# A change to a kernel

A Trainium2 kernel in raw Bass. Each change is traced through the code before it is run; then its result is given, and at the end why.

## The inputs

From the reference program:

~~~python
kernel_name = 'mk_decoder_preln_d1_seqx_r8_9f9217'
~~~

The reference program's inputs, by name, type and shape:

~~~text
x: float32 [128, 64, 128]
ctx_1024: float32 [128, 64, 128]
mask_Bx1xSxS2_bf0: bool [128, 1, 64, 64]
L0_attn_qkv_w: float32 [384, 128]
L0_attn_qkv_b: float32 [384]
L0_attn_out_w: float32 [128, 128]
L0_attn_out_b: float32 [128]
L0_xattn_wq_w: float32 [128, 128]
L0_xattn_wq_b: float32 [128]
L0_xattn_wk_w: float32 [128, 128]
L0_xattn_wk_b: float32 [128]
L0_xattn_wv_w: float32 [128, 128]
L0_xattn_wv_b: float32 [128]
L0_xattn_wo_w: float32 [128, 128]
L0_xattn_wo_b: float32 [128]
L0_xattn_ln_g: float32 [128]
L0_xattn_ln_b: float32 [128]
L0_ffn_centroids: float32 [8, 128]
L0_ffn_ln_g: float32 [8, 128]
L0_ffn_ln_b: float32 [8, 128]
L0_ffn_w1: float32 [8, 512, 128]
L0_ffn_b1: float32 [8, 512]
L0_ffn_w2: float32 [8, 128, 512]
L0_ffn_b2: float32 [8, 128]
~~~

## The kernel

This version passes the check below. Parts that the changes do not touch are left out, as marked.

~~~python
from contextlib import ExitStack
import numpy as np
import concourse.bass as bass
from concourse import mybir
FP32 = mybir.dt.float32
F32R = mybir.dt.float32r
BF16 = mybir.dt.bfloat16
I32 = mybir.dt.int32
U32 = mybir.dt.uint32
ALU = mybir.AluOpType
ACT = mybir.ActivationFunctionType
AX = mybir.AxisListType
P = 128
D = 128
H, HD = 16, 8
SQ = 64
J = 2
TG = J * P
E, F = 8, 512
FC = F // P
EPS = 1e-5
NEG = -1.0e30
RB = 12
ROW = 136
C_M, C_V, C_RS, C_A, C_R, C_C, C_AL, C_ID = range(D, D + 8)
class Steps:
    def __init__(self, sem, names, total):
        self.sem, self.names, self.next, self.total = sem, names.split(), 0, total
    def at(self, n, name):
        if isinstance(n, int):
            n = min(n, self.total - 1)
        return n * len(self.names) + (self.names.index(name) + 1)
    def done(self, name):
        assert self.names[self.next] == name, (self.names[self.next], name)
        self.next = (self.next + 1) % len(self.names)
        return self.sem, 1
class Stage:
    def __init__(self, name, pieces, total, sem):
        self.piece = {}
        for p in pieces.split("|"):
            steps = Steps(sem(f"{name}_{p.split()[0]}"), p, total)
            self.piece.update({step: steps for step in p.split()})
    def done(self, name):
        return self.piece[name].done(name)
class Group:
    def __init__(self, c, it=None):
        self.c, self.it = c, it
        self.n = c if it is None else it * 2 + c
        self.half = c // 2 if it is None else it + c // 2
        self.par = c % 2
    def back(self, k):
        return Group(self.c - k, self.it)
    def within(self, total):
        return self.it is not None or 0 <= self.c < total
class Block:
    def __init__(self, c, it=None, step=0):
        self.c, self.it, self.step = c, it, step
        self.n = c if it is None else it * step + c
        self.half = c // 2 if it is None else it * (step // 2) + c // 2
        self.quarter = c // 4 if it is None else it * (step // 4) + c // 4
        self.turn = c // RB if it is None or step < RB else it * (step // RB) + c // RB
    def within(self, total):
        return self.it is not None or 0 <= self.c < total
    def on(self, k):
        return Block(self.c + k, self.it, self.step)
class Waits:
    passed = None
def wait_for(eng, sem, v, alone=False):
    if not isinstance(v, int):
        eng.wait_ge(sem, v)
        if alone or eng.engine in (mybir.EngineType.Pool, mybir.EngineType.SP):
            eng.sem_inc(Waits.passed, 1)
    elif v > 0:
        eng.wait_ge(sem, v)
def wait(eng, steps, n, name, alone=False):
    if isinstance(steps, Stage):
        steps = steps.piece[name]
    wait_for(eng, steps.sem, steps.at(n, name), alone)
def wait_dma(eng, sems, g, count=1):
    wait_for(eng, sems[g.par], (g.half + 1) * (16 * count))
def decoder_kernel(nc, x, ctx, mask, wself, wcross, bcol, brow, cent, w1t, lngb, b1c, w2t, b2r,
                   consts, negq, negk, padc, out):
    NB = x.shape[0]
    T = NB * SQ
    NT = T // P
    NG = NT // J
    CAP = T + P
    NBLK = NT + E - 1
# ... lines 89 to 95 left out
    rows = nc.dram_tensor("expert_rows", [E * CAP + P, ROW], FP32, kind="Internal").ap()
    es = ExitStack()
    with es:
        def sb(name, shape, dt=FP32):
            return es.enter_context(nc.sbuf_tensor(name, shape, dt))
        def two(name, shape, dt=FP32):
            return [sb(f"{name}_{i}", shape, dt) for i in range(2)]
        def sem(name):
            return es.enter_context(nc.semaphore(name))
        ws = sb("ws", [P, 6, D])
        WQP, WKP, WV, WO = (ws[:, i, :] for i in (1, 3, 4, 5))
        wcx = sb("wcx", [P, 4 * D + E])
        wc = wcx[:, 0:4 * D].rearrange("p (i d) -> p i d", i=4)
        WOX = wcx[:, 3 * D:4 * D + E]
# ... lines 110 to 232 left out
        used_0 = sb("used_0", [P, 1])
        cum = sb("cum", [P, E])
        geb = sb("geb", [P, NBLK, E])
        gnb = sb("gnb", [P, NBLK, E])
        bex = sb("bex", [P, NBLK])
        bst = sb("bst", [P, NBLK])
        bti = sb("bti", [P, 2, NBLK], I32)
        pri = sb("pri", [P, E], I32)
        padt = sb("padt", [P, ROW])
        rb = [sb(f"rb{i}", [P, ROW]) for i in range(RB)]
        tok_i = sb("tok_i", [P, NT], I32)
        xh = two("xh", [P, D])
        bs = [sb(f"bs{i}", [P, D]) for i in range(RB)]
        xhT = two("xhT", [P, P])
        w1b = two("w1b", [P, F])
        hT = two("hT", [P, FC, P])
        yb = two("yb", [P, D])
        yo = [sb(f"yo{i}", [P, D]) for i in range(4)]
        quad = es.enter_context(nc.psum_tensor("quad", [P, 4, 512], FP32))
        side = es.enter_context(nc.psum_tensor("side", [P, 4, 512], FP32))
        bank = [quad[:, i, :] for i in range(4)] + [side[:, i, :] for i in range(4)]
        M = bank[0:2]
        YB = bank[4:6]
        HT = [bank[2:4], bank[6:8]]
        def XT(b):
            return bank[0] if b.c < SHARED else bank[b.c % 2]
        def stage_steps(name, pieces):
            return Stage(name, pieces, NG, sem)
        pe_f = stage_steps("pe_front", "xT | QK | V")
        pe_s = stage_steps("pe_scores_for_max", "s0 s1 s2 s3 | m")
        pe_a = stage_steps("pe_attention", "s0 s1 s2 s3 | p0 | p1")
        pe_t = stage_steps("pe_cross", "cT | out | KV | xT | gram | Q2 | A | o2")
        pe_r = stage_steps("pe_route", "rank")
        ac_l = stage_steps("act_norm_x", "n")
        ac_f = stage_steps("act_front", "xT | V0 V1 | hi")
        ac_a = stage_steps("act_exp", "e0 | e1")
        ac_t = stage_steps("act_cross", "cT | kv | n | xT | Q2 | A | s0 s1")
        ac_r = stage_steps("act_route", "id | ea al1 | neg | ab")
        ac_v = stage_steps("act_variances", "eL | eT nT | eU | eR eR2")
        dv_l = stage_steps("dve_norm_x", "b0 b1 a0 a1")
        dv_f = stage_steps("dve_front", "q1 q2 k1 k2 | sh")
        dv_s = stage_steps("dve_maxima", "m0 | m1")
        ac_s = stage_steps("act_maxima", "x")
        dv_a = stage_steps("dve_attention", "ot | rd | tr")
        dv_t = stage_steps("dve_cross", "x1 | b0 b1 a0 a1 | mt | y1")
        dv_r = stage_steps("dve_route", "w0 w1 | b0 b1 a0 a1 | af | g | i0 i1 | f | o | al | tot | pr | sl | si")
        po_l = stage_steps("pool_norm_x", "pow")
        po_f = stage_steps("pool_front", "qk | lo")
        po_a = stage_steps("pool_attention", "n0 n1")
        po_t = stage_steps("pool_cross", "pow mr | x1b | std pow2 | zg")
        po_r = stage_steps("pool_route", "pow | R mr | z")
        d_x = [sem(f"dma_x{i}") for i in range(2)]
        d_xr = [sem(f"dma_x_again{i}") for i in range(2)]
        d_c = [sem(f"dma_ctx{i}") for i in range(2)]
        d_by = [sem(f"dma_by_head{i}") for i in range(2)]
        d_s = [sem(f"dma_scatter{i}") for i in range(2)]
        d_ident = sem("dma_identity")
        d_wself = sem("dma_self_weights")
        d_rope = sem("dma_rotation")
        d_const = sem("dma_constants")
        d_bias = sem("dma_biases_and_cross_weights")
        d_late = sem("dma_late_constants")
        d_mask = sem("dma_mask")
        d_weights = sem("dma_ffn_weights")
        d_pad = sem("dma_pad_rows")
        s_vec = sem("setup_vector")
        s_pe = sem("setup_tensor")
        s_centre = sem("setup_centred_weights")
        s_tab = sem("block_table")
        s_part = sem("setup_output_bias")
        s_kv = sem("setup_key_value_bias")
        s_mean = sem("setup_row_means")
        s_gain = sem("setup_routing_weights")
        s_turn = sem("setup_turned_weights")
        s_clear = sem("setup_cleared_heads")
        s_masks = sem("setup_scalar_masks")
        s_pads = sem("pad_rows_known")
        s_padt = sem("pad_row_numbers")
        s_zero = sem("setup_vector_zeros")
        s_pool = sem("setup_pool")
        s_mask = sem("setup_mask")
        s_chain = sem("block_table_chain")
        s_early = sem("early_block_table_chain")
        d_rb = [sem(f"dma_rows{i}") for i in range(RB)]
        d_o = [sem(f"dma_out{i}") for i in range(4)]
        ffn = {k: Steps(sem(f"ffn_{k}"), k, NBLK) for k in
               ("pe_xT", "pe_h", "pe_y", "act_xT", "act_w1", "act_relu", "dve_xh", "dve_relu",
                "dve_yb", "dve_yo", "act_base")}
        Waits.passed = sem("waits_passed")
        def wait_b(eng, kind, n):
            wait(eng, ffn[kind], n, kind)
        def wait_rows(eng, b):
            wait_for(eng, d_rb[b.c % RB], (b.turn + 1) * 16)
        def wait_out(eng, b):
            wait_for(eng, d_o[b.c % 4], b.quarter * 16)
        block = es.enter_context(nc.Block())
        DEPTH = 8
        FIRST, TOTAL = DEPTH + 2, NG + DEPTH
        SHARED = 28
        def stage(g, back, op, *args):
            if g.back(back).within(NG):
                op(g.back(back), *args)
        def rounds(one, count, early=None):
            for i in range(count):
                one(Group(i))
                if early:
                    early(i)
        BANK = {
            "max_scores0": bank[0],
            "max_scores1": bank[1],
            "max_scores2": bank[2],
            "max_scores3": bank[3],
            "ctx_turned": bank[4],
            "x_turned": bank[5],
            "values": bank[7],
            "x1_turned": bank[6],
            "cross_keys_values": bank[4],
            "ranks": bank[6],
            "queries_keys": bank[5],
            "cross_queries": bank[7],
            "max_rows": bank[6],
            "scores0": bank[0],
            "scores1": bank[1],
            "scores2": bank[2],
            "scores3": bank[3],
            "projected": bank[4],
            "attended": bank[7],
            "values_keys0": bank[5],
            "values_keys1": bank[6],
            "cross_output": bank[4],
            "weighted": bank[7],
        }
        MOVED = {"ranks": NG - 3, "projected": NG - 1, "attended": NG - 2, "x1_turned": NG - 2,
                 "cross_queries": NG - 2, "cross_output": NG - 2}
        def at(use, g):
            return bank[1] if use in MOVED and g.n >= MOVED[use] else BANK[use]
        N_CONST, N_BIAS, N_LATE, N_WEIGHTS, N_ROPE = 3, 10, 4, 2 * E, 10
        LOAD_AT, WEIGHTS_AT = 4, 10
        KV_READY, OUT_READY, KV_WHOLE, OUT_WHOLE = 8, 9, 3, 4
        CT = 2
        SETUP = bank[4]
        EARLY_AT = (NG - 5, NG - 2, NG - 1, NG, NG + 1, NG + 2)
        def first(eng, g, sem_, count):
            if g.n == 0:
                eng.wait_ge(sem_, count)
        @block.sync
        def _(sp):
            i1 = 4 * SQ + D + P
            def late_loads(i):
                if i == 0:
                    for dst, src in ((cf[:, i1:cf.shape[1]], consts[:, i1:cf.shape[1]]), (nqf[:, :], negq),
                                     (nkf[:, :], negk)):
                        sp.dma_start(dst, src).then_inc(d_const, 16)
                if i == 1:
                    for dst, src in ((br[:, :, :].rearrange("p a d -> p (a d)"), brow.partition_broadcast(P)),
                                     (wc, wcross), (cT, cent),
                                     *[(ln_c[:, r:r + 1], brow[(r + 1) * D:(r + 2) * D].rearrange("(d o) -> d o", o=1))
                                       for r in range(3)]):
                        sp.dma_start(dst, src).then_inc(d_bias, 16)
                    for q in range(4):
                        sp.dma_start(wop[32 * q:32 * q + 32, :],
                                     wself.rearrange("(r i d) a n -> i a r d n", r=4, i=4)[q, 5, :, :, :]
                                     ).then_inc(d_bias, 16)
                k = i - LOAD_AT
                if k == 0:
                    sp.dma_start(mk[:, :, :], m_rows).then_inc(d_mask, 16)
                    for dst, src in ((gb[:, :, :], lngb), (b1[:, :, :], b1c), (padt[:, :], padc)):
                        sp.dma_start(dst, src).then_inc(d_late, 16)
                    sp.dma_start(b2[:, :, :].rearrange("p e d -> p (e d)"),
                                 b2r.partition_broadcast(P)).then_inc(d_late, 16)
                k = i - WEIGHTS_AT
                if 0 <= k < 2 * E:
                    part = slice(k // 2, k // 2 + 1)
                    if k % 2 == 0:
                        sp.dma_start(w1[:, part, :], w1t[:, part, :]).then_inc(d_weights, 16)
                    else:
                        sp.dma_start(w2[:, part, :, :], w2t[:, part, :, :]).then_inc(d_weights, 16)
            def load_x(g):
                wait(sp, ac_l, g.n - 2, "n")
                sp.dma_start(xin[g.par][:, :, :],
                             x_rows[bass.ds(g.n * TG, TG), :].rearrange("(j p) d -> p j d", j=J)
                             ).then_inc(d_x[g.par], 16)
            def load_again(g):
                wait(sp, dv_t, g.n - 2, "x1")
                sp.dma_start(xr[g.par][:, :, :],
                             x_rows[bass.ds(g.n * TG, TG), :].rearrange("(j p) d -> p j d", j=J)
                             ).then_inc(d_xr[g.par], 16)
            def load_ctx(g):
                wait(sp, pe_t, g.n - 2, "cT")
                sp.dma_start(cin[g.par][:, :, :],
                             c_rows[bass.ds(g.n * TG, TG), :].rearrange("(j p) d -> p j d", j=J)
                             ).then_inc(d_c[g.par], 16)
            def by_head(g):
                first(sp, g, s_clear, 2)
                wait(sp, pe_s, g.n - 2, "s3")
                wait(sp, pe_a, g.n - 2, "s3")
                wait(sp, po_f, g.n, "qk")
                for i in range(4):
                    sp.dma_start(ex[g.par][i:P:4, i, :, :], qk[g.par][i:P:4, :, :]).then_inc(d_by[g.par], 16)
            def one(g):
                stage(g, 4, load_again)
                stage(g, 0, load_x)
                stage(g, 1, by_head)
                stage(g, 0, load_ctx)
            rounds(one, NG + 4, early=late_loads)
            sp.wait_ge(s_padt, 1)
            sp.dma_start(rows[E * CAP:E * CAP + P, :], padt[:, :]).then_inc(d_pad, 16)
            def fetch(b):
                if b.c >= RB:
                    wait_out(sp, b.on(4 - RB))
                wait_b(sp, "dve_yo", b.n - RB)
                at = nc.sync.value_load(bti[0:1, 1, bass.ds(b.n, 1)], min_val=0, max_val=E * CAP)
                sp.dma_start(rb[b.c % RB][:, :], rows[bass.ds(at, P), :]).then_inc(d_rb[b.c % RB], 16)
            sp.wait_ge(s_tab, 1)
            sp.wait_ge(d_s[0], 16 * J * ((GT + 1) // 2))
            sp.wait_ge(d_s[1], 16 * J * (GT // 2))
            for c in range(NB1 - 4):
                fetch(Block(c))
            sp.wait_ge(s_pads, 1)
            for e in range(E):
                at = nc.sync.value_load(pri[0:1, e:e + 1], min_val=0, max_val=(e + 1) * CAP - P)
                sp.dma_start(rows[bass.ds(at, P), :], padt[:, :]).then_inc(d_pad, 16)
            for c in range(NB1 - 4, NB1):
                fetch(Block(c))
            sp.wait_ge(d_pad, 16 * (E + 1))
            sp.wait_ge(s_tab, 2)
            sp.wait_ge(d_s[0], 16 * J * ((NG + 1) // 2))
            sp.wait_ge(d_s[1], 16 * J * (NG // 2))
            for c in range(NB1, NBLK):
                fetch(Block(c))
            for i in range(4):
                sp.wait_ge(d_o[i], 16 * ((NBLK - i + 3) // 4))
        @block.tensor
        def _(pe):
            mm, tr = nc.tensor.matmul, nc.tensor.transpose
            pe.wait_ge(d_wself, 16)
            pe.wait_ge(s_pool, 1)
            mm(M[0][:, 0:3 * D].rearrange("p (a d) -> p a d", d=D), mean_m[:, :], ws[:, 0:5:2, :], start=True, stop=True
               ).then_inc(s_pe, 1)
            pe.wait_ge(d_ident, 16)
            BEFORE = {
                "max_scores0": [(ac_a, "e0", -1), (dv_s, "m0", -1)],
                "max_scores1": [(ac_a, "e0", -1), (dv_s, "m0", -1)],
                "max_scores2": [(ac_a, "e1", -1), (dv_s, "m1", -1)],
                "max_scores3": [(ac_a, "e1", -1), (dv_s, "m1", -1)],
                "ctx_turned": [(dv_t, "y1", -3), (dv_t, "x1", -2), (ac_t, "kv", -1), (ac_t, "cT", -1)],
                "x_turned": [(dv_t, "mt", -3), (dv_f, "k2", -1), (ac_f, "xT", -1)],
                "values": [(dv_a, "ot", -2), (ac_t, "A", -4), (ac_t, "Q2", -4), (ac_f, "V1", -1)],
                "x1_turned": [(dv_t, "mt", 1), (ac_s, "x", 1), (dv_r, "tot", -3), (ac_t, "xT", -1)],
                "cross_keys_values": [(ac_t, "cT", 0), (dv_t, "y1", -3), (dv_t, "x1", -2), (ac_t, "kv", -1)],
                "ranks": [(ac_t, "xT", 2), (dv_t, "mt", 3), (ac_s, "x", 3), (dv_r, "tot", -1)],
                "queries_keys": [(ac_f, "xT", 0), (dv_t, "mt", -3), (dv_f, "k2", -1)],
                "cross_queries": [(ac_f, "V1", 3), (dv_a, "ot", 1), (ac_t, "A", -1), (ac_t, "Q2", -1)],
                "max_rows": [(dv_r, "tot", -4), (ac_t, "xT", -2), (dv_t, "mt", -1), (ac_s, "x", -1)],
                "scores0": [(dv_s, "m0", 0), (ac_a, "e0", -1)],
                "scores1": [(dv_s, "m0", 0), (ac_a, "e0", -1)],
                "scores2": [(dv_s, "m1", 0), (ac_a, "e1", -1)],
                "scores3": [(dv_s, "m1", 0), (ac_a, "e1", -1)],
                "projected": [(ac_t, "kv", 1), (ac_t, "cT", 1), (dv_t, "y1", -2), (dv_t, "x1", -1)],
                "attended": [(ac_t, "Q2", 0), (ac_f, "V1", 3), (dv_a, "ot", 1), (ac_t, "A", -1)],
                "values_keys0": [(dv_f, "k2", 2), (ac_f, "xT", 2), (dv_t, "mt", -1)],
                "values_keys1": [(ac_s, "x", 0), (dv_r, "tot", -4), (ac_t, "xT", -2), (dv_t, "mt", -1)],
                "cross_output": [(dv_t, "x1", 1), (ac_t, "kv", 2), (ac_t, "cT", 2), (dv_t, "y1", -1)],
                "weighted": [(ac_t, "A", -2), (ac_t, "Q2", -2), (ac_f, "V1", 1), (dv_a, "ot", -1)],
            }
            DRAIN = {
                ("x1_turned", -2): (ac_a, "e0", -1),
                ("cross_queries", -2): (ac_t, "xT", -2),
                ("attended", -2): (ac_t, "Q2", -2),
                ("cross_output", -2): (ac_t, "A", -2),
                ("projected", -1): (dv_t, "y1", -2),
                ("ranks", -3): (dv_t, "x1", -1),
                ("x1_turned", -1): (dv_r, "tot", -3),
                ("cross_queries", -1): (ac_t, "xT", -1),
                ("attended", -1): (ac_t, "Q2", -1),
                ("cross_output", -1): (ac_t, "A", -1),
                ("ranks", -2): (dv_t, "y1", -1),
                ("ranks", -1): (dv_r, "tot", -2),
            }
            setup = {"bank": None}
            def free(g, use):
                if (use, g.n - NG) in DRAIN:
                    stage, name, n = DRAIN[use, g.n - NG]
                    wait(pe, stage, NG + n, name)
                    return
                if setup["bank"] is not None and BANK[use] is setup["bank"]:
                    pe.wait_ge(s_part, 1)
                    setup["bank"] = None
                for stage, name, ahead in BEFORE[use] if g.n < FIRST or g.n >= NG - FIRST else BEFORE[use][:1]:
                    wait(pe, stage, g.n + ahead, name)
            def constants():
                pe.wait_ge(d_bias, 16 * N_BIAS)
                pe.wait_ge(s_masks, 1)
                to = SETUP
                mm(to[:, 0:D], bvx[:, :], WO, start=True, stop=True)
                mm(to[:, D:2 * D], mean_m[:, :], wc[:, 0, :], start=True, stop=True)
                mm(to[:, 2 * D:2 * D + E], mean_m[:, :], cT, start=True, stop=True).then_inc(s_pe, 1)
                setup["bank"] = to
            def x_turned(g):
                wait(pe, ac_l, g.n, "n")
                free(g, "x_turned")
                for j in range(J):
                    last = tr(BANK["x_turned"][:, j * P:(j + 1) * P], xn[g.par][:, j, :], identf)
                last.then_inc(*pe_f.done("xT"))
            def queries_keys(g):
                first(pe, g, s_centre, 1)
                wait(pe, ac_f, g.n, "xT")
                free(g, "queries_keys")
                for i, w in enumerate((WQP, WKP)):
                    last = mm(BANK["queries_keys"][:, i * TG:(i + 1) * TG], w, xT[g.par][:, :], start=True, stop=True)
                last.then_inc(*pe_f.done("QK"))
                if g.n == 1:
                    constants()
            def values(g):
                first(pe, g, s_centre, 1)
                wait(pe, ac_f, g.n, "xT")
                free(g, "values")
                for j in range(J):
                    last = mm(BANK["values"][:, j * D:(j + 1) * D], xT[g.par][:, j * P:(j + 1) * P], WV,
                              start=True, stop=True)
                last.then_inc(*pe_f.done("V"))
            def max_scores(g):
                first(pe, g, s_zero, 4)
                first(pe, g, s_masks, 1)
                for r_ in range(4):
                    free(g, f"max_scores{r_}")
                for h_ in range(2):
                    for r_ in range(4):
                        strip = slice(32 * r_, 32 * r_ + 32)
                        mm(quad[:, r_, :].rearrange("p (x k) -> p x k", k=SQ)[:, :, 32 * h_:32 * h_ + 32],
                           row_q[strip, h_, :, :].rearrange("p b q -> p (b q)"),
                           late_k[strip, :].unsqueeze(1).broadcast_to((32, 4 * J, 32)),
                           start=h_ == 0, stop=False, tile_position=(32 * r_, 0))
                wait_dma(pe, d_by, g, 4)
                for j in range(J):
                    for b in range(2):
                        own = slice((2 * j + b) * SQ, (2 * j + b + 1) * SQ)
                        for r_ in range(4):
                            strip = slice(32 * r_, 32 * r_ + 32)
                            last = mm(quad[64 * b:64 * b + 64, r_, 256 * j:256 * j + 256],
                                      qk[g.par][strip, 0, own], ex[g.par][strip, :, 1, own],
                                      start=False, stop=j == J - 1, tile_position=(32 * r_, 64 * b))
                            if j == J - 1 and b == 1:
                                last.then_inc(*pe_s.done(f"s{r_}"))
            def max_rows(g):
                first(pe, g, s_zero, 4)
                wait(pe, ac_f, g.n, "hi")
                wait(pe, po_f, g.n, "lo")
                free(g, "max_rows")
                for j in range(J):
                    for b in range(2):
                        last = mm(BANK["max_rows"][:, j * SQ:(j + 1) * SQ],
                                  mt[g.par][:, b, j, :, :].rearrange("p r c -> p (r c)"),
                                  ident_b[:, 64 * b:64 * b + 64], start=j == 0 and b == 0, stop=j == J - 1 and b == 1)
                last.then_inc(*pe_s.done("m"))
            def scores(g):
                first(pe, g, s_vec, 1)
                first(pe, g, s_masks, 1)
                for r_ in range(4):
                    free(g, f"scores{r_}")
                wait_dma(pe, d_by, g, 4)
                for j in range(J):
                    for b in range(2):
                        own = slice((2 * j + b) * SQ, (2 * j + b + 1) * SQ)
                        for r_ in range(4):
                            strip = slice(32 * r_, 32 * r_ + 32)
                            mm(quad[64 * b:64 * b + 64, r_, 256 * j:256 * j + 256],
                               qk[g.par][strip, 1, own], ex[g.par][strip, :, 0, own],
                               start=j == 0, stop=False, tile_position=(32 * r_, 64 * b))
                for h_ in range(2):
                    for r_ in range(4):
                        strip = slice(32 * r_, 32 * r_ + 32)
                        mm(quad[:, r_, :].rearrange("p (x q) -> p x q", q=SQ)[:, :, 32 * h_:32 * h_ + 32],
                           row_kk[strip, h_, :, :].rearrange("p b k -> p (b k)"),
                           early_q[strip, :].unsqueeze(1).broadcast_to((32, 4 * J, 32)),
                           start=False, stop=False, tile_position=(32 * r_, 0))
                wait(pe, ac_s, g.n, "x")
                for i in range(4):
                    for r_ in range(4):
                        strip = slice(32 * r_, 32 * r_ + 32)
                        last = mm(quad[:, r_, :].rearrange("p (j i q) -> p j i q", j=J, i=4)[:, :, i, :],
                                  pick[strip, i, :, :].rearrange("p b k -> p (b k)"),
                                  shift[g.par][strip, :].rearrange("p (j q) -> p j q", j=J),
                                  start=False, stop=i == 3, tile_position=(32 * r_, 0))
                        if i == 3:
                            last.then_inc(*pe_a.done(f"s{r_}"))
            def weighted(g, h_):
                wait(pe, ac_a, g.n, f"e{h_}")
                if h_ == 0:
                    wait(pe, ac_f, g.n, "V1")
                    free(g, "weighted")
                to = BANK["weighted"].rearrange("p (j a r q) -> p j a r q", j=J, a=2, r=4)
                for r_ in (2 * h_, 2 * h_ + 1):
                    for j in range(J):
                        for i in range(4):
                            last = mm(to[32 * i:32 * i + 32, j, :, r_, :], vau[g.par][:, j, 4 * r_ + i, :],
                                      prob[g.par][:, r_, (4 * j + i) * SQ:(4 * j + i + 1) * SQ],
                                      start=True, stop=True, tile_position=(0, 32 * i))
                last.then_inc(*pe_a.done(f"p{h_}"))
            def ctx_turned(g):
                wait_dma(pe, d_c, g)
                free(g, "ctx_turned")
                if g.n == CT:
                    pe.wait_ge(s_gain, 3)
# ... lines 637 to 658 left out
            def x1_turned(g):
                wait(pe, ac_t, g.n, "n")
                free(g, "x1_turned")
                if g.n == 0:
                    wait(pe, ac_t, CT, "cT")
                    mm(at("x1_turned", g)[:, TG:TG + E], woT[:, :], gc[:, 0:E], start=True, stop=True)
                for j in range(J):
                    last = tr(at("x1_turned", g)[:, j * P:(j + 1) * P], xn1[g.par][:, j, 0:D], identf)
                last.then_inc(*pe_t.done("xT"))
# ... lines 668 to 683 left out
            def cross_queries(g):
                first(pe, g, s_part, 1)
                wait(pe, ac_t, g.n, "xT")
                free(g, "cross_queries")
                mm(at("cross_queries", g)[:, 0:TG], wc[:, 0, :], xT1[g.par][:, :], start=True, stop=True
                   ).then_inc(*pe_t.done("Q2"))
# ... lines 690 to 714 left out
            def cross_output(g):
                free(g, "cross_output")
                W = D + 3 * E
# ... lines 718 to 744 left out
            def one(g):
                stage(g, 4, max_scores)
                stage(g, 4, ctx_turned)
                stage(g, 2, x_turned)
                stage(g, 3, values)
                stage(g, 6, x1_turned)
                stage(g, 4, cross_keys_values)
                stage(g, 8, ranks)
                stage(g, 2, queries_keys)
                stage(g, 6, cross_queries)
                stage(g, 4, max_rows)
                stage(g, 4, scores)
                stage(g, 5, projected)
                stage(g, 6, attended)
                stage(g, 4, values_keys)
                stage(g, 6, cross_output)
                stage(g, 4, weighted, 0)
                stage(g, 4, weighted, 1)
            def expert(b):
                if b.c == NB1:
                    pe.wait_ge(s_tab, 2)
                return nc.tensor.value_load(bti[0:1, 0, bass.ds(b.n, 1)], min_val=0, max_val=E - 1)
            def transposed(b):
                if b.c == 0:
                    wait(pe, ac_a, NG - 1, "e0")
                if 0 < b.c <= SHARED:
                    wait_b(pe, "act_xT", b.n - 1)
                if b.c == SHARED + 1:
                    wait(pe, dv_r, NG - 1, "tot")
                wait_b(pe, "dve_xh", b.n)
                tr(XT(b)[:, 0:P], xh[b.c % 2][:, :], identf).then_inc(*ffn["pe_xT"].done("pe_xT"))
# ... lines 776 to 862 left out
            def norm_x(g):
                wait(ac, pe_f, g.n - 2, "xT")
                wait(ac, po_l, g.n, "pow")
                for j in range(J):
                    last = act(xn[g.par][:, j, :], xin[g.par][:, j, :], ACT.Copy, scale=rs["L"][g.par][:, j:j + 1])
                last.then_inc(*ac_l.done("n"))
            def x_turned(g):
                wait(ac, pe_f, g.n - 2, "QK")
                wait(ac, pe_f, g.n - 2, "V")
                wait(ac, pe_f, g.n, "xT")
                cp(xT[g.par][:, :], BANK["x_turned"][:, 0:TG]).then_inc(*ac_f.done("xT"))
                if g.n == 1:
                    masks()
            def values(g):
                first(ac, g, s_pool, 2)
                wait(ac, pe_a, g.n - 2, "p1")
                wait(ac, pe_f, g.n, "V")
                for b in range(2):
                    cp(vau[g.par][64 * b:64 * b + 64, :, :, 16 * b:16 * b + HD],
                       BANK["values"][64 * b:64 * b + 64, 0:TG].rearrange("p (j h d) -> p j h d", j=J, h=H)
                       ).then_inc(*ac_f.done(f"V{b}"))
            def max_by_head(g):
                wait(ac, pe_a, g.n - 2, "s3")
                wait(ac, pe_s, g.n, "m")
                cp(shift[g.par][:, :], BANK["max_rows"][:, 0:J * SQ]).then_inc(*ac_s.done("x"))
# ... lines 888 to 897 left out
            def exp(g, h_):
                wait(ac, pe_a, g.n - 2, f"p{h_}")
                wait(ac, pe_a, g.n, f"s{2 * h_ + 1}")
                act(prob[g.par][:, 2 * h_:2 * h_ + 2, :], quad[:, 2 * h_:2 * h_ + 2, :], ACT.Exp
                    ).then_inc(*ac_a.done(f"e{h_}"))
            def ctx_turned(g):
                wait(ac, pe_t, g.n - 2, "KV")
                wait(ac, pe_t, g.n, "cT")
                if g.n == CT:
                    cp(woT[:, :], BANK["ctx_turned"][:, TG:TG + P])
                    act(kr, BANK["ctx_turned"][:, TG + P:TG + P + 3 * E], ACT.Copy, scale=float(D)
                        ).then_inc(s_turn, 1)
                cp(cxT[g.par][:, :], BANK["ctx_turned"][:, 0:TG]).then_inc(*ac_t.done("cT"))
            def cross_keys_values(g):
                wait(ac, pe_t, g.n - 2, "gram")
                wait(ac, pe_t, g.n, "KV")
                cp(kv2[g.par][:, :, :, :].rearrange("p j a d -> p (j a d)"), BANK["cross_keys_values"][:, :]
                   ).then_inc(*ac_t.done("kv"))
            def norm_x1(g):
                wait(ac, pe_t, g.n - 2, "xT")
                wait(ac, dv_t, g.n - 2, "y1")
                wait(ac, po_t, g.n, "mr")
                for j in range(J):
                    last = act(xn1[g.par][:, j, 0:D], x1[g.par][:, j, :], ACT.Identity, scale=rs["T"][g.par][:, j:j + 1],
                               bias=mr[g.par][:, j:j + 1])
                last.then_inc(*ac_t.done("n"))
            def x1_turned(g):
                wait(ac, pe_t, g.n - 2, "o2")
                wait(ac, pe_t, g.n, "xT")
                if g.n == 0:
                    cp(wcx[:, 4 * D:4 * D + E], at("x1_turned", g)[:, TG:TG + E])
                cp(xT1[g.par][:, :], at("x1_turned", g)[:, 0:TG]).then_inc(*ac_t.done("xT"))
            def cross_queries(g):
                wait(ac, pe_t, g.n - 2, "A")
                wait(ac, pe_t, g.n, "Q2")
                act(q2[g.par][:, :], at("cross_queries", g)[:, 0:TG], ACT.Identity, bias=bc[:, 4:5]
                    ).then_inc(*ac_t.done("Q2"))
            def attended(g):
                wait(ac, pe_t, g.n - 2, "o2")
                wait(ac, pe_t, g.n, "A")
                cp(av[g.par][:, :], at("attended", g)[:, 0:TG]).then_inc(*ac_t.done("A"))
            def squares(g):
                wait(ac, dv_t, g.n, "y1")
                for j in range(J):
                    act(ysq[j][:, :], y1[g.par][:, j, 0:D], ACT.Square, accum_out=ss[g.par][:, j:j + 1]
                        ).then_inc(*ac_t.done(f"s{j}"))
                wait(ac, po_t, g.n - 2, "pow2")
                wait(ac, ac_t, g.n, "s1")
                act(ve["U"][g.par][:, :], ss[g.par][:, :], ACT.Copy, scale=1.0 / D, bias=EPS
                    ).then_inc(*ac_v.done("eU"))
            def var_x(g):
                wait(ac, po_l, g.n - 2, "pow")
                wait(ac, dv_l, g.n, "a1")
                act(ve["L"][g.par][:, :], mv["L"][g.par][:, :, 1], ACT.Copy, bias=EPS).then_inc(*ac_v.done("eL"))
            def var_x1(g):
                wait(ac, po_t, g.n - 2, "std")
                wait(ac, po_t, g.n - 2, "mr")
                wait(ac, dv_t, g.n, "a1")
                act(ve["T"][g.par][:, :], mv["T"][g.par][:, :, 1], ACT.Copy, bias=EPS).then_inc(*ac_v.done("eT"))
                act(ng[g.par][:, :], mv["T"][g.par][:, :, 0], ACT.Copy, scale=-1.0).then_inc(*ac_v.done("nT"))
            def var_x2(g):
                wait(ac, po_r, g.n - 2, "pow")
                wait(ac, dv_r, g.n, "a1")
                act(ve2[g.par][:, :, 0], pay[g.par][:, :, C_V], ACT.Copy, bias=EPS).then_inc(*ac_v.done("eR"))
                act(ve2[g.par][:, :, 1], pay[g.par][:, :, C_V], ACT.Copy, scale=1.0 + EPS, bias=EPS * EPS
                    ).then_inc(*ac_v.done("eR2"))
# ... lines 964 to 972 left out
            def token_ids(g):
                first(ac, g, s_pool, 2)
                first(ac, g, s_vec, 1)
                wait_dma(ac, d_s, g.back(2), J)
                cp(pay[g.par][:, :, C_ID].bitcast(I32), tok_i[:, g.n * J:(g.n + 1) * J]).then_inc(*ac_r.done("id"))
            def exp_affinity(g):
                wait(ac, dv_r, g.n - 2, "al")
                wait(ac, po_r, g.n, "z")
                act(ea[g.par][:, :], zn[g.par][:, :], ACT.Exp, scale=-1.0).then_inc(*ac_r.done("ea"))
                wait(ac, ac_r, g.n, "ea")
                act(ea1[g.par][:, :], ea[g.par][:, :], ACT.Copy, bias=1.0).then_inc(*ac_r.done("al1"))
                wait(ac, po_r, g.n, "mr")
                act(pay[g.par][:, :, C_C], pay[g.par][:, :, C_C], ACT.Copy, scale=-1.0).then_inc(*ac_r.done("neg"))
            def turned(b, e):
                wait_b(ac, "pe_xT", b.n)
                act(xhT[b.c % 2][:, :], XT(b)[:, 0:P], ACT.Identity, scale=gb[:, 0, bass.ds(e, 1)],
                    bias=gb[:, 1, bass.ds(e, 1)]).then_inc(*ffn["act_xT"].done("act_xT"))
            def relu(b, e):
                u = b.c % 2
                wait_b(ac, "pe_h", b.n)
                for c in range(2):
                    last = act(hT[u][:, c, :], HT[u][0][:, c * P:(c + 1) * P], ACT.Relu,
                               bias=b1[:, bass.ds(e, 1), c])
                last.then_inc(*ffn["act_relu"].done("act_relu"))
            def expert(b):
                if b.c == NB1:
                    ac.wait_ge(s_tab, 2)
                return nc.scalar.value_load(bti[0:1, 0, bass.ds(b.n, 1)], min_val=0, max_val=E - 1)
            def stage_w1(b, e):
                u = b.c % 2
                cp(w1b[u][:, :], w1[:, bass.ds(e, 1), :].rearrange("p e f -> p (e f)")
                   ).then_inc(*ffn["act_w1"].done("act_w1"))
            def base(b):
                q = b.c % RB
                wait_rows(ac, b)
                wait_b(ac, "dve_yo", b.n - RB)
                act(bs[q][:, :], rb[q][:, 0:D], ACT.Identity, scale=rb[q][:, C_R:C_R + 1],
                    bias=rb[q][:, C_C:C_C + 1]).then_inc(*ffn["act_base"].done("act_base"))
            def first_two(b):
                ac.wait_ge(d_late, 16 * N_LATE)
                ac.wait_ge(d_weights, 16 * N_WEIGHTS)
                ac.wait_ge(s_tab, 1)
                e0, e1 = expert(b), expert(b.on(1))
                stage_w1(b, e0)
                stage_w1(b.on(1), e1)
                return e0, e1
            def one(g):
                stage(g, 5, var_x1)
                stage(g, 1, norm_x)
                stage(g, 6, squares)
                stage(g, 5, norm_x1)
                stage(g, 3, ctx_turned)
                stage(g, 1, x_turned)
                stage(g, 7, exp_affinity)
                stage(g, 5, x1_turned)
                stage(g, 2, values)
                stage(g, 3, max_high)
                stage(g, 6, scaled_scores)
                stage(g, 6, token_ids)
                stage(g, 5, cross_queries)
                stage(g, 3, max_by_head)
                stage(g, 6, var_x2)
                stage(g, 3, cross_keys_values)
                stage(g, 3, exp, 0)
                stage(g, 0, var_x)
                stage(g, 5, attended)
                stage(g, 3, exp, 1)
# ... lines 1040 to 1053 left out
            def step(b, e0, last):
                e2 = expert(b.on(2)) if b.c + 2 < last else None
                relu(b, e0)
                base(b)
                if e2 is not None:
                    stage_w1(b.on(2), e2)
                    turned(b.on(2), e2)
                return e2
# ... lines 1062 to 1109 left out
            def stats(stage, g, src, dst, key, b, a):
                for j in range(J):
                    v.bn_stats(stat[key][g.par][:, j, :], src(j)).then_inc(*stage.done(f"{b}{j}"))
                for j in range(J):
                    wait(dv, stage, g.n, f"{b}{j}")
                    v.bn_aggr(dst(j), stat[key][g.par][:, j, :]).then_inc(*stage.done(f"{a}{j}"))
# ... lines 1116 to 1164 left out
            def key_value_bias(second):
                in_parts(br[:, 4:6, :].rearrange("p a d -> p (a d)"), bkv[:, :], 0, s_kv, second)
# ... lines 1167 to 1187 left out
            def output_bias(second):
                dv.wait_ge(s_part, 1)
                dv.wait_ge(s_turn, 1)
                in_parts(orow[:, :], bo[:, :], 1, s_part, second)
            def bias_parts(i):
                if i in (5, 6):
                    key_value_bias(i == 6)
                if i in (7, 8):
                    output_bias(i == 8)
# ... lines 1197 to 1220 left out
            def partners(g):
                wait(dv, po_f, g.n - 2, "qk")
                wait(dv, dv_f, g.n, "k2")
                v.stream_shuffle(t3[g.par][:, :, :].rearrange("p a t -> p (a t)"),
                                 t2[g.par][:, :, :].rearrange("p a t -> p (a t)"),
                                 [p ^ 16 for p in range(32)]).then_inc(*dv_f.done("sh"))
                if g.n == 1:
                    centred()
# ... lines 1229 to 1237 left out
            def weighted_turned(g):
                wait(dv, po_a, g.n - 2, "n1")
                wait(dv, pe_a, g.n, "p1")
                v.transpose(ot[g.par][:, :, :, :, :].rearrange("p j x b t -> p (j x b t)"),
                            BANK["weighted"]).then_inc(*dv_a.done("ot"))
            def inverse(g):
                wait(dv, po_a, g.n - 2, "n1")
                wait(dv, dv_a, g.n, "ot")
                v.reciprocal(rd[g.par][:, :, :, :], ot[g.par][:, :, :, :, HD]).then_inc(*dv_a.done("rd"))
            def turned_back(g):
                wait(dv, pe_t, g.n - 2, "out")
                wait(dv, po_a, g.n, "n1")
                v.transpose(ont[g.par][:, :, :, :, :].rearrange("p j b a q -> p (j b a q)"),
                            on[g.par][:, :, :, :, :].rearrange("p j b x d -> p (j b x d)")
                            ).then_inc(*dv_a.done("tr"))
            def x1_sum(g):
                wait_dma(dv, d_xr, g)
                wait(dv, dv_r, g.n - 2, "w1")
                wait(dv, dv_t, g.n - 2, "a1")
                wait(dv, pe_t, g.n, "out")
                v.tensor_tensor(x1[g.par][:, :, :].rearrange("p j d -> p (j d)"), at("projected", g)[:, 0:TG],
                                xr[g.par][:, :, :].rearrange("p j d -> p (j d)"), ALU.add
                                ).then_inc(*dv_t.done("x1"))
            def stats_x1(g):
                wait(dv, dv_t, g.n, "x1")
                wait(dv, ac_v, g.n - 2, "nT")
                stats(dv_t, g, lambda j: x1[g.par][:, j, :], lambda j: mv["T"][g.par][:, j, :], "T", "b", "a")
            def own_head(g):
                wait(dv, pe_t, g.n - 2, "A")
                wait(dv, pe_t, g.n, "gram")
                v.tensor_tensor(mt2[g.par][:, :, :, :],
                                side[:, 1:1 + 2, 0:J * SQ].rearrange("p b (j d) -> p b j d", d=SQ),
                                headmask64[:, :].unsqueeze(1).unsqueeze(1).broadcast_to((P, 2, J, SQ)), ALU.mult
                                ).then_inc(*dv_t.done("mt"))
# ... lines 1272 to 1282 left out
            def x2_sum(g):
                wait(dv, po_t, g.n, "x1b")
                wait(dv, po_t, g.n, "zg")
                wait(dv, po_t, g.n, "pow2")
                wait_dma(dv, d_s, g.back(2), J)
                for j in range(J):
                    v.scalar_tensor_tensor(pay[g.par][:, j, 0:D], yg[g.par][:, j, :], sc[g.par][:, j, 0:1],
                                           x1[g.par][:, j, :], ALU.mult, ALU.add).then_inc(*dv_r.done(f"w{j}"))
            def stats_x2(g):
                wait(dv, dv_r, g.n, "w1")
                stats(dv_r, g, lambda j: pay[g.par][:, j, 0:D], lambda j: pay[g.par][:, j, C_M:C_V + 1],
                      "R", "b", "a")
            def affinities(g):
                wait(dv, ac_r, g.n, "ab")
                wait(dv, dv_r, g.n - 2, "i1")
                v.tensor_reduce(af[g.par][:, :, :],
                                y1[g.par][:, :, D:D + 3 * E].rearrange("p j (a e) -> p j e a", e=E), AX.X, ALU.add).then_inc(*dv_r.done("af"))
            def largest(g):
                wait(dv, po_r, g.n - 2, "z")
                wait(dv, dv_r, g.n - 2, "i1")
                wait(dv, dv_r, g.n, "af")
                v.tensor_reduce(best[g.par][:, :], af[g.par][:, :, :], AX.X, ALU.max).then_inc(*dv_r.done("g"))
            def largest_at(g):
                wait(dv, dv_r, g.n - 2, "f")
                wait(dv, dv_r, g.n, "g")
                for j in range(J):
                    v.scalar_tensor_tensor(at8[g.par][:, j, :], af[g.par][:, j, :], best[g.par][:, j:j + 1],
                                           rank8[:, :], ALU.is_equal, ALU.mult).then_inc(*dv_r.done(f"i{j}"))
            def first_of_them(g):
                wait(dv, dv_r, g.n - 2, "o")
                wait(dv, dv_r, g.n, "i1")
                v.tensor_reduce(lead[g.par][:, :], at8[g.par][:, :, :], AX.X, ALU.max).then_inc(*dv_r.done("f"))
            def choose(g):
                wait(dv, dv_r, g.n, "f")
                wait(dv, dv_r, g.n - 2, "pr")
                wait(dv, pe_r, g.n - 2, "rank")
                v.scalar_tensor_tensor(ohb[g.par][:, 0:J, :], lead[g.par][:, :].unsqueeze(2).broadcast_to((P, J, E)),
                                       1.0, rank8[:, :].unsqueeze(1).broadcast_to((P, J, E)), ALU.max,
                                       ALU.is_equal).then_inc(*dv_r.done("o"))
            def rows_in(b):
                q = b.c % RB
                wait_rows(dv, b)
                wait_b(dv, "pe_xT", b.n - 2)
                v.tensor_scalar(xh[b.c % 2][:, :], rb[q][:, 0:D], rb[q][:, C_M:C_M + 1],
                                rb[q][:, C_A:C_A + 1], ALU.subtract, ALU.mult
                                ).then_inc(*ffn["dve_xh"].done("dve_xh"))
            def relu(b, e):
                u = b.c % 2
                wait_b(dv, "pe_h", b.n)
                for c in range(2, FC):
                    last = v.tensor_scalar(hT[u][:, c, :], HT[u][1][:, (c - 2) * P:(c - 1) * P],
                                           b1[:, bass.ds(e, 1), c], 0.0, ALU.add, ALU.max)
                last.then_inc(*ffn["dve_relu"].done("dve_relu"))
            def expert(b):
                if b.c == NB1:
                    dv.wait_ge(s_tab, 2)
                return nc.vector.value_load(bti[0:1, 0, bass.ds(b.n, 1)], min_val=0, max_val=E - 1)
            def alpha(g):
                wait(dv, ac_r, g.n, "al1")
                v.reciprocal(pay[g.par][:, :, C_AL], ea1[g.par][:, :]).then_inc(*dv_r.done("al"))
            def counted(g):
                wait(dv, pe_r, g.n, "rank")
                v.tensor_copy(cnt[:, :], at("ranks", g)[:, J * E:(J + 1) * E]).then_inc(*dv_r.done("tot"))
                if g.n == GT - 1:
                    wait(dv, dv_r, g.n, "tot")
                    dv.wait_ge(s_early, 1)
                    v.scalar_tensor_tensor(te[:, :], cnt[:, :], -float(P - 1), over[:, :], ALU.add, ALU.add
                                           ).then_inc(s_early, 1)
            def own_rank(g):
                wait(dv, dv_r, g.n - 2, "sl")
                wait(dv, pe_r, g.n, "rank")
                v.tensor_tensor(rk[g.par][:, :, :], at("ranks", g)[:, 0:J * E].rearrange("p (j e) -> p j e", e=E),
                                ohb[g.par][:, 0:J, :], ALU.mult).then_inc(*dv_r.done("pr"))
            def slots(g):
                wait(dv, dv_r, g.n, "pr")
                wait(dv, dv_r, g.n - 2, "si")
                v.tensor_reduce(slf[g.par][:, :], rk[g.par][:, :, :], AX.X, ALU.add).then_inc(*dv_r.done("sl"))
                wait(dv, dv_r, g.n, "sl")
                wait_dma(dv, d_s, g.back(2), J)
                v.tensor_scalar(sli[g.par][:, :], slf[g.par][:, :], 0.0, None, ALU.add).then_inc(*dv_r.done("si"))
            def one(g):
                bias_parts(g.c)
                if g.c in EARLY_AT:
                    early_table(EARLY_AT.index(g.c))
                stage(g, 4, weighted_turned)
                stage(g, 7, choose)
                stage(g, 4, inverse)
                stage(g, 3, row_max, 0)
                stage(g, 3, row_max, 1)
                stage(g, 6, x2_sum)
                stage(g, 7, own_rank)
                stage(g, 7, alpha)
                stage(g, 7, counted)
                stage(g, 7, slots)
                stage(g, 4, turned_back)
                stage(g, 6, stats_x2)
                stage(g, 1, rotate)
                stage(g, 6, affinities)
                stage(g, 0, stats_x)
                stage(g, 4, x1_sum)
                stage(g, 4, stats_x1)
                stage(g, 6, largest)
                stage(g, 6, largest_at)
                stage(g, 3, own_head)
                stage(g, 6, first_of_them)
                stage(g, 5, y_sum)
                stage(g, 1, partners)
# ... lines 1390 to 1506 left out
            def chosen(g):
                largest(g)
                largest_at(g)
                first_of_them(g)
                choose(g)
# ... lines 1512 to 1594 left out
            def cleared():
                for k in range(2):
                    v.memset(pay[k][:, :, :], 0.0)
                    last = v.memset(vau[k][:, :, :, :], 0.0)
                last.then_inc(s_pool, 1)
            def std_x(g):
                wait(po, ac_l, g.n - 2, "n")
                wait(po, ac_v, g.n, "eL")
                v.tensor_tensor(rs["L"][g.par][:, :], ve["L"][g.par][:, :], half[:, 0:J], ALU.pow
                                ).then_inc(*po_l.done("pow"))
                if g.n == 1:
                    cleared()
            def rotated(g):
                wait_dma(po, d_by, g.back(2), 4)
                wait(po, pe_s, g.n - 2, "s3")
                wait(po, pe_a, g.n - 2, "s3")
                wait(po, dv_f, g.n, "sh")
                v.tensor_tensor(qk[g.par][:, :, :], t1[g.par][:, :, :], t3[g.par][:, :, :], ALU.subtract
                                ).then_inc(*po_f.done("qk"))
            def max_low(g):
                wait(po, pe_s, g.n - 2, "m")
                wait(po, ac_f, g.n, "hi")
                for b in range(2):
                    last = v.tensor_tensor(mt[g.par][:, b, :, :, 8 * b + 4:8 * b + 8],
                                           mx[g.par][:, :, :].rearrange("p r (j i) -> p j r i", i=4),
                                           mt[g.par][:, b, :, :, 8 * b:8 * b + 4], ALU.add)
                last.then_inc(*po_f.done("lo"))
            def divide(g):
                wait(po, dv_a, g.n - 2, "tr")
                wait(po, dv_a, g.n, "rd")
                for b in range(2):
                    v.tensor_tensor(on[g.par][:, :, b, :, :],
                                    ot[g.par][:, :, :, b, 0:HD],
                                    rd[g.par][:, :, :, b].unsqueeze(3).broadcast_to((P, J, 8, HD)), ALU.mult
                                    ).then_inc(*po_a.done(f"n{b}"))
# ... lines 1630 to 1638 left out
            def offset_x1(g):
                first(po, g, d_bias, 16 * N_BIAS)
                wait(po, dv_t, g.n, "a1")
                wait(po, ac_t, g.n, "n")
                v.tensor_tensor(x1[g.par][:, :, :], x1[g.par][:, :, :],
                                LNB.unsqueeze(1).broadcast_to((P, J, D)), ALU.add).then_inc(*po_t.done("x1b"))
# ... lines 1645 to 1653 left out
            def gain(g):
                wait(po, dv_r, g.n - 2, "w1")
                wait(po, dv_t, g.n, "y1")
                v.tensor_tensor(yg[g.par][:, :, :], y1[g.par][:, :, 0:D], LNG.unsqueeze(1).broadcast_to((P, J, D)),
                                ALU.mult).then_inc(*po_t.done("zg"))
            def std_x2(g):
                wait(po, ac_v, g.n, "eR2")
                v.tensor_tensor(pay[g.par][:, :, C_RS:C_A + 1], ve2[g.par][:, :, :],
                                half[:, :].rearrange("p (j a) -> p j a", a=2), ALU.pow).then_inc(*po_r.done("pow"))
            def row_scalars(g):
                px = pay[g.par]
                if g.n == 0:
                    po.wait_ge(s_mask, 3)
                wait(po, po_r, g.n, "pow")
                v.tensor_tensor(px[:, :, C_R], pen[:, g.n * J:(g.n + 1) * J], px[:, :, C_RS], ALU.add
                                ).then_inc(*po_r.done("R"))
                v.tensor_tensor(px[:, :, C_C], px[:, :, C_M], px[:, :, C_RS], ALU.mult).then_inc(*po_r.done("mr"))
            def scaled_affinity(g):
                wait(po, ac_r, g.n - 2, "ea")
                wait(po, po_r, g.n, "pow")
                wait(po, dv_r, g.n, "g")
                v.tensor_tensor(zn[g.par][:, :], best[g.par][:, :], pay[g.par][:, :, C_RS], ALU.mult
                                ).then_inc(*po_r.done("z"))
# ... lines 1677 to 1685 left out
            def one(g):
                stage(g, 6, std_y)
                stage(g, 4, divide)
                stage(g, 3, max_low)
                stage(g, 7, scatter_rows, 0)
                stage(g, 7, scatter_rows, 1)
                stage(g, 5, offset_x1)
                stage(g, 6, std_x2)
                stage(g, 0, std_x)
                stage(g, 6, row_scalars)
                stage(g, 4, std_x1)
                stage(g, 5, gain)
                stage(g, 6, scaled_affinity)
                stage(g, 1, rotated)
# ... lines 1700 to 1705 left out
            def scatter(b):
                number = rb[b.c % RB][:, C_ID:C_ID + 1].bitcast(I32)
                wait_b(po, "dve_yo", b.n)
                v.indirect_dma_start(
                    out=o_rows, out_offset=bass.IndirectOffsetOnAxis(ap=number, axis=0),
                    in_=yo[b.c % 4][:, :], in_offset=None, bounds_check=T - 1, oob_is_err=False
                ).then_inc(d_o[b.c % 4], 16)
# ... lines 1713 to 1785 left out
def kernel(x, ctx_1024, mask_Bx1xSxS2_bf0, L0_attn_qkv_w, L0_attn_qkv_b, L0_attn_out_w, L0_attn_out_b,
# ... lines 1787 to 1815 left out
    args = [nc.dram_tensor(n, v.shape, mybir.dt.from_np(v.dtype), kind="ExternalInput").ap()
            for n, v in arrays.items()]
    args.append(nc.dram_tensor("out", x.shape, FP32, kind="ExternalOutput").ap())
# ... lines 1819 to 1822 left out
~~~

## The check

Each version is built for the chip and then run in the instruction-level simulator with its race detector on. The run must end, and the outputs must be finite and agree with the reference within bounds. A version can fail by a data race, a semaphore race, a deadlock, NaN or inf, wrong values, a read of memory that it has not written, or a refusal by the build. The simulator fills memory that was never written with NaN and refuses most reads of bytes that still belong to an earlier tile. The race detector takes semaphore waits and drains, with what follows from them, as order. Queue order serves between TensorE's matmuls and transposes, except in the row-tile case below; on another engine it does not order a compute instruction's write after an earlier compute instruction's read, whatever the distance. It also counts as data races, when nothing orders them, two engines on one PSUM bank and 32-partition quadrant, reads included; two matmuls from different row tiles of one tiling mode into one bank and quadrant; and two Pool instructions in which different Q7 cores both read or both write the same 16 partitions, the cores being counted from each operand's start partition. A wait on an engine's compute instruction covers its earlier compute instructions. Most reads of SBUF or PSUM bytes last written under another tensor's name are refused, padding included.

## Change 1, to the kernel above

~~~diff
--- before.py
+++ after.py
@@ -430,10 +430,10 @@
                 for i in range(4):
                     sp.dma_start(ex[g.par][i:P:4, i, :, :], qk[g.par][i:P:4, :, :]).then_inc(d_by[g.par], 16)
             def one(g):
+                stage(g, 0, load_x)
+                stage(g, 0, load_ctx)
                 stage(g, 4, load_again)
-                stage(g, 0, load_x)
-                stage(g, 1, by_head)
-                stage(g, 0, load_ctx)
+                stage(g, 2, by_head)
             rounds(one, NG + 4, early=late_loads)
             sp.wait_ge(s_padt, 1)
             sp.dma_start(rows[E * CAP:E * CAP + P, :], padt[:, :]).then_inc(d_pad, 16)
~~~

### Trace

1. The diff has one hunk, in the sync engine's `one(g)`. 
 - `load_x` (buffer `xin`, semaphores `d_x`) moves to the front of the round. 
 - `load_ctx` (`cin`, `d_c`) moves from last to second. 
 - `load_again` (`xr`, `d_xr`) moves from first to third. 
 - `by_head` (`ex` from `qk`, `d_by`) stays last but its lag goes from 1 to 2, so round i copies group i-2. 
 - No buffer, shape, count or increment changes. Only the order of blocking waits on the SP queue changes.

2. Waits per function, from `Steps.at` = n * len(names) + index + 1, with nonpositive values skipped. 
 - `load_x(g)`: `wait(sp, ac_l, g.n - 2, "n")`, value g-1. 
 - `load_ctx(g)`: `wait(sp, pe_t, g.n - 2, "cT")`; the piece "cT" has one name, so the value is g-1. 
 - `load_again(g)`: `x1` of g-2. 
 - `by_head(g)`: `s_clear` for group 0, both `s3` of g-2, and `qk` of g.
 
 SP meets these in program order, and each holds back everything behind it.

3. SP trips after the change. 
 - Round 0: `load_x(0)` (value -1, no wait), `load_ctx(0)` (no wait); `load_again(-4)` and `by_head(-2)` are outside `within`. Then `late_loads(0)`. 
 - Round 1: `load_x(1)` and `load_ctx(1)` have value 0, no wait. Then `late_loads(1)`. No by-head copy has been issued so far; formerly round 1 issued `by_head(0)`. 
 - Round 2: `load_x(2)` waits for `ac_l` n >= 1, `load_ctx(2)` waits for `cT` >= 1, and then comes `by_head(0)`.

4. Can `load_x(2)` pass? `norm_x(0)` runs in ScalarE round 1. It needs `po_l` pow of group 0, which rests on the statistics of `xin[0]`, loaded in round 0. Parts of that chain are left out (`stats_x`), but the printed waits ask for nothing SP issues later. It closes as reachable.

5. Can `load_ctx(2)` pass? It needs the TensorE `cT` step of group 0. In TensorE's `one(g)` the first two lines are `stage(g, 4, max_scores)` and `stage(g, 4, ctx_turned)`. So `ctx_turned(0)` runs in TensorE round 4, directly after `max_scores(0)`. The tail of `ctx_turned` is left out. The printed TensorE work before round 4 is the setup matmul, `x_turned(0)`, `queries_keys(0)`, `values(0)` and the next groups' versions; these signal only `s_pe` and pieces of `pe_f`, never `cT`.

6. What does `max_scores(0)` wait for? After its row matmuls it has `wait_dma(pe, d_by, g, 4)`. For group 0 that is `d_by[0]` >= (0+1) * 64 = 64. The only printed producer of `d_by[0]` is `by_head`, with four copies of 16 each. For group 0 those copies are now issued in SP round 2, after `load_ctx(2)`.

7. Is this a closed circle? SP stands at `load_ctx(2)` for `cT` of group 0. TensorE stands in `max_scores(0)` for `d_by[0]` >= 64, ahead of `ctx_turned(0)` in its own stream. `by_head(0)` stands behind `load_ctx(2)` on SP. Could the TensorE queue run ahead? The Trainium skill says that queue pulls only weight loads ahead of matmuls and keeps matmuls in program order, so the transposes of `ctx_turned(0)` cannot pass the blocked matmuls. The circle closes, whatever the DMA timing.

8. Did the old order escape it? There, `by_head(1)` came before `load_ctx(2)` in round 2, and `by_head(0)` was in round 1. So when SP waited for `cT` of group 0, `d_by[0]` was already on its way to 64. The general form in a middle round i is the same: `load_ctx(i)` needs `cT(i-2)`, which needs `max_scores(i-2)`, which needs `by_head(i-2)`, now later in the same round.

9. Does group 2 exist? `g.n == CT` with `CT = 2` is used in `ctx_turned`, and `EARLY_AT` starts at `NG - 5`, so NG exceeds 2 and round 2 does issue `load_ctx(2)`.

10. Remaining places. `load_again` sits behind the same stop but in later rounds (`load_again(0)` is in round 4), which SP never reaches. The last round would be NG+3, and `by_head(NG-1)` falls in round NG+1, inside the range. Buffer reuse keeps the same waits as before, so no race arises from moving the calls.

11. Weighing: the circle in steps 5 to 7 is certain on every schedule and is met at SP round 2, before any output is formed. The forecast is a deadlock between SP, TensorE and the by-head copies.

Verdict before the run: it deadlocks (chance of passing: 2 in 100).

### Result

The version deadlocked.

~~~text
DeadlockException: Deadlock detected!
simulate(): machine quiescent with 55 timeline(s) still parked — deadlock:
  core 0 I-11996: parked on SemWait { wait: SyncWait { sync_type: semaphore, id: 108, ant_name: Some("pe_cross_cT"), wait_mode: sem_ge_imm, wait_value: Some(1), wait_reg: None }, receive_overhead_ns: 8 }
  core 0 I-17682: parked on SemWait { wait: SyncWait { sync_type: semaphore, id: 103, ant_name: Some("pe_scores_for_max_s0"), wait_mode: sem_ge_imm, wait_value: Some(2), wait_reg: None }, receive_overhead_ns: 7 }
[cut]
~~~

## Trying a fix

Steps 5 to 7 found it: `pe_cross_cT` 1 is `load_ctx(2)`; `pe_scores_for_max_s0` 2 is `s1` of group 0, likely awaited by the left-out `row_max`. `load_ctx` must follow `by_head`, and also `load_again`: `ctx_turned(2)` waits for `x1` of group 0. Moving it last cures both; the message is cut.

~~~diff
--- before.py
+++ after.py
@@ -432,7 +432,7 @@
             def one(g):
                 stage(g, 0, load_x)
-                stage(g, 0, load_ctx)
                 stage(g, 4, load_again)
                 stage(g, 2, by_head)
+                stage(g, 0, load_ctx)
             rounds(one, NG + 4, early=late_loads)
             sp.wait_ge(s_padt, 1)
~~~

In round i, `load_ctx(i)` needs `cT` of i-2, hence `by_head(i-2)` and, through `x1_sum`, `load_again(i-4)`; both now precede it. `load_x` stays first and the lag of 2 stays. Reuse of `qk`, `ex` and `d_by` keeps its waits, and `by_head(i-2)` needs only `s3` of i-4 and `qk` of i-2, which rest on earlier loads. The remaining risk is a dependence in left-out lines, such as `rotate`; a pass is likely. Chance of passing: 90 in 100.

The patched version passed the check.

The pass confirms that with `load_ctx` last SP reaches every copy; it gives up the early `load_ctx` and was not run on a chip. No run tested the place of `load_again` alone. "`pe_cross_cT` 1 is `load_ctx(2)`" is too firm, since ScalarE's `ctx_turned(0)` waits for the same value. "needs only `s3` of i-4 and `qk` of i-2" omits `s_clear` for group 0. `row_max` was a guess at left-out lines.

## Why change 1 failed

The deciding rule comes from the code: a wait must not precede, on its own queue, work that satisfies it, directly or through other queues. Before the change, `load_again` stood ahead of `load_ctx` in each round, and `by_head` with its lag of 1 had issued group i-2 in the round before `load_ctx(i)`, which protected these lines. A chip would hang too (not run): the Trainium skill's TensorE page keeps matmuls in program order, and its page on debugging hangs lists unsatisfiable semaphore waits as a cause.

The trace in hindsight. The forecast of a deadlock was right, and steps 5 to 7 decided it.

Step 5 has one false detail: "`values(0)` and the next groups' versions". Before TensorE's round 4 the next group has only `x_turned(1)` and `queries_keys(1)`; `values(1)` falls in round 4, after `ctx_turned(0)`. The finding stands, since that call signals `pe_f` only. Step 1 is also wrong that `by_head` "stays last": it stood third, ahead of `load_ctx`, and the change moves it to the end, as step 8 implies.

Step 10 looks at `load_again` only as blocked by the first stop. By the code it would close a second circle in round 4, which no run showed by itself; the patched version keeps it ahead of `load_ctx`.

Step 4 rested on the left-out `stats_x`. Step 9's reading of NG is an inference from constants; a parked wait on `pe_cross_cT` at 1 agrees with it but also fits ScalarE. The pass of the patched version shows that the lag of 2 for `by_head` and the early `load_x` do no harm in that order.

To carry over. When calls on a queue that issues DMAs are reordered or given a new lag, take each blocking wait in every early round until all the waits in its chain have begun to count, follow its producer to every DMA that producer needs, and check that each such DMA that this same queue issues stands ahead of the wait.
